# Three-layer CIN kernel in raw engine code: paired first layer, split-precision second layer over four engines, and third layer reduced through G

A Trainium2 kernel in raw Bass, reviewed for correctness before it was run.

## The reference

~~~python
import numpy as np
import jax
import jax.numpy as jnp
def _softmax(x, axis=-1):
    return jax.nn.softmax(x, axis=axis)
def _gelu(x):
    return jax.nn.gelu(x, approximate=True)
def _silu(x):
    return jax.nn.silu(x)
def _sigmoid(x):
    return jax.nn.sigmoid(x)
def _layernorm(x, axis=-1, eps=1e-05):
    m = jnp.mean(x, axis=axis, keepdims=True)
    v = jnp.var(x, axis=axis, keepdims=True)
    return (x - m) / jnp.sqrt(v + eps)
def _scatter_add(tgt, idx, src, axis=0):
    return tgt.at[idx].add(src)
def _segment_sum(src, seg, n):
    return jax.ops.segment_sum(src, seg, n)
kernel_name = 'mk_rec_standalone_d1_rec_r8_11a73a'
def setup_inputs(seed: int=0):
    np.random.seed(seed)
    _w = jnp.asarray
    def _rec_inputs():
        import jax
        import jax.numpy as jnp
        _rk = jax.random.key(seed)
        r_x = -0.000611745 + 1.00059 * jax.random.normal(jax.random.fold_in(_rk, 1), (512, 39, 16), jnp.float32)
        return r_x
    r_x = _rec_inputs()
    def _L0_rec_setup():
        import jax, jax.numpy as jnp
        import numpy as np
        F0 = 39
        CIN_SIZES = [128, 128, 128]
        B, D = (512, 16)
        def _cin_forward(x, weights, biases):
            x0 = x
            xk = x
            fields = [F0] + CIN_SIZES
            outs = []
            for idx, s in enumerate(CIN_SIZES):
                fk = fields[idx]
                w = weights[idx].reshape(F0, fk, s)
                out = jnp.einsum('bid,bjd,ijs->bsd', x0, xk, w) + biases[idx][None, :, None]
                outs.append(out)
                xk = out
            res = jnp.concatenate(outs[1:], axis=1)
            return jnp.sum(res, axis=-1)
        key = jax.random.key(seed)
        ks = jax.random.split(key, 7)
        fields = [F0] + CIN_SIZES
        inp = {'x': jax.random.normal(ks[0], (B, F0, D), dtype=jnp.float32)}
        for i, s in enumerate(CIN_SIZES):
            m = fields[i] * F0
            inp[f'w{i}'] = jax.random.normal(ks[1 + 2 * i], (m, s), dtype=jnp.float32) * (2.0 / (m + s)) ** 0.5
            inp[f'b{i}'] = jax.random.normal(ks[2 + 2 * i], (s,), dtype=jnp.float32) * 0.02
        return inp
    _L0_rec_all = _L0_rec_setup()
    _L0_rec_in = {k: v for k, v in _L0_rec_all.items() if k in ('w0', 'b0', 'w1', 'b1', 'w2', 'b2')}
    del _L0_rec_all
    return {'r_x': r_x, 'L0_rec_w0': _L0_rec_in['w0'], 'L0_rec_b0': _L0_rec_in['b0'], 'L0_rec_w1': _L0_rec_in['w1'], 'L0_rec_b1': _L0_rec_in['b1'], 'L0_rec_w2': _L0_rec_in['w2'], 'L0_rec_b2': _L0_rec_in['b2']}
def reference(r_x, L0_rec_w0, L0_rec_b0, L0_rec_w1, L0_rec_b1, L0_rec_w2, L0_rec_b2):
    import jax
    import jax.numpy as jnp
    def _L0_rec_ref(x, w0, b0, w1, b1, w2, b2):
        import jax, jax.numpy as jnp
        import numpy as np
        F0 = 39
        CIN_SIZES = [128, 128, 128]
        B, D = (512, 16)
        def _cin_forward(x, weights, biases):
            x0 = x
            xk = x
            fields = [F0] + CIN_SIZES
            outs = []
            for idx, s in enumerate(CIN_SIZES):
                fk = fields[idx]
                w = weights[idx].reshape(F0, fk, s)
                out = jnp.einsum('bid,bjd,ijs->bsd', x0, xk, w) + biases[idx][None, :, None]
                outs.append(out)
                xk = out
            res = jnp.concatenate(outs[1:], axis=1)
            return jnp.sum(res, axis=-1)
        return _cin_forward(x, [w0, w1, w2], [b0, b1, b2])
    y = _L0_rec_ref(r_x, L0_rec_w0, L0_rec_b0, L0_rec_w1, L0_rec_b1, L0_rec_w2, L0_rec_b2)
    return y
_drawn_inputs = setup_inputs
def setup_inputs(seed=0):
    import zlib
    import numpy as np
    out = dict(_drawn_inputs(seed))
    spreads = {}
    factors = {'L0_rec_b0': 3.951}
    for name, (base, spread) in spreads.items():
        noise = np.random.default_rng([zlib.crc32(name.encode()), seed]).standard_normal(out[name].shape)
        drawn = base * np.exp(spread * noise) if base else spread * noise
        out[name] = jnp.asarray(drawn.astype(out[name].dtype))
    for name, factor in factors.items():
        out[name] = (out[name] * factor).astype(out[name].dtype)
    return out
~~~

## The kernel

A first version; none has passed the check yet.

The kernel computes the three-layer interaction network on one core, working through 64 tiles of 128 (batch, d) positions in 16 groups. Layer 0 uses the symmetry of x_i·x_j, so 20 cyclic shifts replace 39×39 pairs. Layer 1 runs as three f32r matmuls on high and low halves; VectorE and ScalarE share the weighting by x, and GpSimd adds ScalarE's products. Layer 2 is summed over d first, by collecting G = h1ᵀ·(x masked per batch row), so that only 39 fp32 matmuls remain at the end.

~~~python
import concourse.bass as bass
from concourse import mybir
from contextlib import ExitStack
B, F, D, S = 512, 39, 16, 128
P = 128
N = B * D
NT = N // P
TG = 4
NG = NT // TG
GN = TG * P
BT = P // D
BG = TG * BT
SHIFTS = F // 2 + 1
SC = P // F
NCH = -(-SHIFTS // SC)
ROWS = [F * min(SC, SHIFTS - SC * c) for c in range(NCH)]
R = F * SC
QI = 4
NQ = -(-F // QI)
WIDE = [min(QI, F - QI * k) for k in range(NQ)]
NV = (NQ + 1) // 2
NS = NQ // 2
VOPS = sum(WIDE[0::2])
GQ = TG * NQ
GC = F + 1
RING = 3
PG = 2
FOLD = 5
ADDS = NS - 1
L0_AT = [4 * c + 5 for c in range(NCH)]
G_AT = 8
def build(nc, xt2, xn, w0p, w0q, w1, w2, b0, b1, b2, mask, ident, out):
    f32 = mybir.dt.float32
    f32r = mybir.dt.float32r
    ALU = mybir.AluOpType
    ACT = mybir.ActivationFunctionType
    ctx = ExitStack()
    with ctx:
        def sb(name, shape, dt=f32):
            return ctx.enter_context(nc.sbuf_tensor(name, shape, dt))
        def pb(name):
            return ctx.enter_context(nc.psum_tensor(name, [P, 512], f32))
        def sem(name):
            return ctx.enter_context(nc.semaphore(name))
        w0s = sb("w0s", [R, NCH, S])
        w1h = sb("w1h", [P, F * S], f32r)
        w1l = sb("w1l", [P, F * S], f32r)
        xa = [sb(f"xa{p}", [R, GN]) for p in range(2)]
        xb = sb("xb", [P, 2, NCH, GN])
        xg = [sb(f"xg{p}", [P, TG, F]) for p in range(2)]
        xs = [sb(f"xs{p}", [P, TG, 2, F]) for p in range(2)]
        z = [sb(f"z{p}", [R, GN]) for p in range(2)]
        h0h = [sb(f"h0h{p}", [P, GN], f32r) for p in range(2)]
        h0l = [sb(f"h0l{p}", [P, GN], f32r) for p in range(2)]
        acc = [sb(f"acc{p}", [P, QI * S]) for p in range(2)]
        prod = sb("prod", [P, NS, QI * S])
        psum_q = [sb(f"sumq{p}", [P, QI * S]) for p in range(2)]
        h1 = sb("h1", [P, S])
        h1h = sb("h1h", [P, S], f32r)
        h1l = sb("h1l", [P, S], f32r)
        xblk = [sb(f"xblk{p}", [P, 2, GC, BT], f32r) for p in range(2)]
        gg = [sb(f"gg{p}", [P, GC, BG]) for p in range(2)]
        G = sb("G", [P, NG, GC, BG])
        b0c = sb("b0c", [P, 1])
        b2c = sb("b2c", [P, 1])
        b2d = sb("b2d", [P, 1])
        b1r = sb("b1r", [P, S])
        msk = sb("msk", [P, BT])
        idn = sb("idn", [P, P])
        one = sb("one", [P, 1])
        STG = -(-F * S // (GC * BG))
        w1f = G[:, NG - STG:NG, :, :].rearrange("p g c b -> p (g c b)")[:, 0:F * S]
        w0a = G[0:R, 0:1, :, :].rearrange("p g c b -> p (g c b)")[:, 0:NCH * S].rearrange("p (c s) -> p c s", c=NCH)
        w0b = G[0:R, 1:2, :, :].rearrange("p g c b -> p (g c b)")[:, 0:NCH * S].rearrange("p (c s) -> p c s", c=NCH)
        y2s, y1s = acc
        osb = prod
        bankv = [pb(f"bankv{n}") for n in range(RING)]
        banks = [pb(f"banks{n}") for n in range(RING)]
        bankh = pb("bankh")
        bankg = pb("bankg")
        s_const = sem("const_loaded")
        s_w0in = sem("w0_loaded")
        s_w1in = [sem(f"w1_loaded{n}") for n in range(2)]
        s_w2in = sem("w2_loaded")
        s_x = [sem(f"x_loaded{p}") for p in range(2)]
        s_xp = [sem(f"x_pairs_loaded{p}") for p in range(2)]
        s_w0 = sem("w0_summed")
        s_w1h = sem("w1_rounded")
        s_w1l = sem("w1_split")
        s_b2 = sem("b2_scaled")
        s_z = sem("pairs_ready")
        s_l0 = sem("pairs_used")
        s_h0h = sem("h0_rounded")
        s_h0l = sem("h0_split")
        s_t = sem("quad_ready")
        s_v = sem("quad_summed")
        s_s = sem("quad_multiplied")
        s_q = sem("products_summed")
        s_f = sem("tile_folded")
        s_xs = sem("x_split")
        s_xk = sem("blocks_ready")
        s_mk = sem("blocks_cleared")
        s_g = sem("g_ready")
        s_ge = sem("g_copied")
        s_gs = [sem(f"g_stored{p}") for p in range(2)]
        s_y = sem("y2_ready")
        s_yc = sem("y2_copied")
        s_yt = sem("y_turned")
        s_yo = sem("y_copied")
        s_out = sem("y_stored")
        w2v = xb[:, :, :, :].rearrange("p a c n -> p (a c n)")[:, 0:F * S]
        block = ctx.enter_context(nc.Block())
        def bodies(eng, body):
            body(0, True, False)
            with eng.Fori(1, NG // PG - 1) as r:
                body(r, False, False)
            body(NG // PG - 1, False, True)
        @block.sync
        def _(sp):
            def load_pairs(col, p):
                x0 = xt2[0:F, bass.ds(col, GN)]
                for s in range(SC):
                    sp.dma_start(xa[p][s * F:(s + 1) * F, :], x0).then_inc(s_xp[p], 16)
                    n = NCH if SC * (NCH - 1) + s < SHIFTS else NCH - 1
                    sp.dma_start(xb[s * F:(s + 1) * F, p, 0:n, :],
                                 bass.AP(x0.tensor, x0.offset + s * N, [[N, F], [SC * N, n], [1, GN]])
                                 ).then_inc(s_xp[p], 16)
            def load_columns(tile, p):
                sp.dma_start(xg[p][:, :, :], xn[:, bass.ds(tile, TG), :]).then_inc(s_x[p], 16)
            for p in range(PG):
                load_pairs(p * GN, p)
                load_columns(p * TG, p)
            def body(r, first, last):
                for p in range(PG):
                    g = r * PG + p
                    col, tile, before = (v if isinstance(v, int) else sp.snap(v)
                                         for v in ((g + 2) * GN, (g + 1) * TG, g - 1))
                    if not last:
                        sp.wait_ge(s_z, (g + 1) * NCH)
                        load_pairs(col, p)
                    elif p == 0:
                        sp.wait_ge(s_z, NG * NCH)
                        sp.dma_start(w2v, w2).then_inc(s_w2in, 16)
                    if first and p == 0:
                        continue
                    if first:
                        sp.wait_ge(s_w1l, NQ)
                        sp.wait_ge(s_w1h, NQ)
                        sp.wait_ge(s_w0, 1)
                    sp.wait_ge(s_ge, g * TG)
                    sp.dma_start(G[:, bass.ds(before, 1), :, :], gg[1 - p][:, :, :]).then_inc(s_gs[1 - p], 16)
                    if not (last and p == PG - 1):
                        load_columns(tile, 1 - p)
            bodies(sp, body)
            sp.wait_ge(s_ge, NT)
            sp.dma_start(G[:, NG - 1:NG, :, :], gg[(NG - 1) % 2][:, :, :]).then_inc(s_gs[(NG - 1) % 2], 16)
            for bt in range(B // P):
                sp.wait_ge(s_yo, bt + 1)
                sp.dma_start(out[bt * P:(bt + 1) * P, :], osb[:, bt, 0:2 * S]).then_inc(s_out, 16)
            sp.wait_ge(s_out, 16 * (B // P))
        @block.scalar
        def _(act):
            act.dma_start(w0a, w0p).then_inc(s_w0in, 16)
            act.dma_start(w0b, w0q).then_inc(s_w0in, 16)
            half = F * S // 2 // 512 * 512
            act.dma_start(w1f[:, 0:half], w1[:, 0:half]).then_inc(s_w1in[0], 16)
            act.dma_start(b0c[:, :], b0).then_inc(s_const, 16)
            act.dma_start(b2c[:, :], b2).then_inc(s_const, 16)
            act.dma_start(b1r[:, :], b1.partition_broadcast(P)).then_inc(s_const, 16)
            act.dma_start(msk[:, :], mask).then_inc(s_const, 16)
            act.dma_start(idn[:, :], ident).then_inc(s_const, 16)
            act.dma_start(w1f[:, half:F * S], w1[:, half:F * S]).then_inc(s_w1in[1], 16)
            def round_h0(g, p):
                act.wait_ge(s_l0, (g + 1) * NCH)
                nc.scalar.activation(h0h[p][:, :], bankh[:, :], ACT.Identity,
                                     bias=b0c[:, 0:1]).then_inc(s_h0h, 1)
            def copy_g(t, q, p):
                act.wait_ge(s_g, t + 1)
                nc.scalar.activation(gg[p][:, :, q * BT:(q + 1) * BT],
                                     bankg[:, 0:GC * BT].rearrange("p (c b) -> p c b", b=BT),
                                     ACT.Copy).then_inc(s_ge, 1)
            act.wait_ge(s_const, 16 * 5)
            nc.scalar.mul(b2d[:, :], b2c[:, :], float(D)).then_inc(s_b2, 1)
            round_h0(0, 0)
            for k in range(NQ):
                lo, hi = QI * S * k, QI * S * k + S * WIDE[k]
                act.wait_ge(s_w1in[hi > half], 16)
                nc.scalar.activation(w1h[:, lo:hi], w1f[:, lo:hi], ACT.Copy).then_inc(s_w1h, 1)
            def body(r, first, last):
                for p in range(PG):
                    g = r * PG + p
                    act.wait_ge(s_x[p], (r + 1) * 16)
                    for q in range(TG):
                        t = g * TG + q
                        ti = p * TG + q
                        for n in range(NS):
                            k = 2 * n + 1
                            act.wait_ge(s_t, g * GQ + (q * NQ + k + 1))
                            if not (first and ti == 0):
                                act.wait_ge(s_q, t * ADDS + (max(n, 1) - ADDS))
                            bank = banks[n % RING]
                            for m in range(WIDE[k]):
                                i = QI * k + m
                                a = nc.scalar.activation(prod[:, n, m * S:(m + 1) * S],
                                                         bank[:, m * S:(m + 1) * S], ACT.Copy,
                                                         scale=xg[p][:, q, i:i + 1])
                            a.then_inc(s_s, 1)
                            if q == TG - 1 and n == 0 and not (last and p == PG - 1):
                                round_h0(g + 1, 1 - p)
                        if not (first and ti == 0):
                            pt = p if q else 1 - p
                            if q == 1 and not (first):
                                act.wait_ge(s_gs[p], r * 16)
                            copy_g(t - 1, (q - 1) % TG, pt)
            bodies(act, body)
            copy_g(NT - 1, TG - 1, (NG - 1) % 2)
            act.wait_ge(s_gs[0], 16 * (NG // 2))
            act.wait_ge(s_gs[1], 16 * (NG // 2))
            nc.scalar.activation(y1s[:, :].rearrange("p (g b) -> p g b", b=BG), G[:, :, F, :],
                                 ACT.Copy).then_inc(s_yc, 1)
            act.wait_ge(s_y, 1)
            act.wait_ge(s_b2, 1)
            nc.scalar.activation(y2s[:, :], bankh[:, :], ACT.Identity, bias=b2d[:, 0:1]).then_inc(s_yc, 1)
        @block.vector
        def _(dve):
            def pairs(g, c, p):
                nc.vector.tensor_tensor(z[c % 2][0:ROWS[c], :], xa[p][0:ROWS[c], :],
                                        xb[0:ROWS[c], p, c, :], ALU.mult).then_inc(s_z, 1)
            def split_h0(g, p):
                dve.wait_ge(s_h0h, g + 1)
                nc.vector.scalar_tensor_tensor(out=h0l[p][:, :], in0=bankh[:, :], scalar=b0c[:, 0:1],
                                               in1=h0h[p][:, :].bitcast(f32), op0=ALU.add,
                                               op1=ALU.subtract).then_inc(s_h0l, 1)
            def fold(t, a):
                dve.wait_ge(s_q, (t + 1) * ADDS)
                dve.wait_ge(s_v, (t + 1) * VOPS)
                s4 = acc[a]
                nc.vector.tensor_tensor(s4[:, :], s4[:, :], psum_q[a][:, :], ALU.add).then_inc(s_f, 1)
                dve.wait_ge(s_f, t * FOLD + 1)
                nc.vector.tensor_tensor(s4[:, 0:2 * S], s4[:, 0:2 * S], s4[:, 2 * S:4 * S],
                                        ALU.add).then_inc(s_f, 1)
                dve.wait_ge(s_f, t * FOLD + 2)
                nc.vector.tensor_tensor(h1[:, :], s4[:, 0:S], s4[:, S:2 * S], ALU.add).then_inc(s_f, 1)
                dve.wait_ge(s_f, t * FOLD + 3)
                if not (isinstance(t, int) and t == 0):
                    dve.wait_ge(s_g, t)
                nc.vector.tensor_copy(h1h[:, :], h1[:, :]).then_inc(s_f, 1)
                dve.wait_ge(s_f, t * FOLD + 4)
                nc.vector.tensor_tensor(h1l[:, :], h1[:, :], h1h[:, :].bitcast(f32),
                                        ALU.subtract).then_inc(s_f, 1)
            dve.wait_ge(s_w0in, 32)
            nc.vector.tensor_tensor(w0s[:, :, :], w0a, w0b, ALU.add).then_inc(s_w0, 1)
            dve.wait_ge(s_xp[0], 16 * 2 * SC)
            for c in range(NCH):
                if c >= 2:
                    dve.wait_ge(s_l0, c - 1)
                pairs(0, c, 0)
            dve.wait_ge(s_const, 16 * 5)
            split_h0(0, 0)
            for k in range(NQ):
                lo, hi = QI * S * k, QI * S * k + S * WIDE[k]
                dve.wait_ge(s_w1h, k + 1)
                nc.vector.tensor_tensor(w1l[:, lo:hi], w1f[:, lo:hi], w1h[:, lo:hi].bitcast(f32),
                                        ALU.subtract).then_inc(s_w1l, 1)
            def body(r, first, last):
                for p in range(PG):
                    g = r * PG + p
                    dve.wait_ge(s_x[p], (r + 1) * 16)
                    for q in range(TG):
                        t = g * TG + q
                        ti = p * TG + q
                        a = ti % 2
                        done = 0
                        for n in range(NV):
                            k = 2 * n
                            dve.wait_ge(s_t, g * GQ + (q * NQ + k + 1))
                            bank = bankv[n % RING]
                            for m in range(WIDE[k]):
                                i = QI * k + m
                                part = acc[a][:, m * S:(m + 1) * S]
                                tq = bank[:, m * S:(m + 1) * S]
                                x = xg[p][:, q, i:i + 1]
                                if n == 0 and m == 0:
                                    ins = nc.vector.scalar_tensor_tensor(out=part, in0=tq, scalar=x, in1=b1r[:, :],
                                                                         op0=ALU.mult, op1=ALU.add)
                                elif n == 0:
                                    ins = nc.vector.tensor_scalar(part, tq, x, None, ALU.mult)
                                else:
                                    dve.wait_ge(s_v, t * VOPS + (done - QI + 1))
                                    ins = nc.vector.scalar_tensor_tensor(out=part, in0=tq, scalar=x, in1=part,
                                                                         op0=ALU.mult, op1=ALU.add)
                                ins.then_inc(s_v, 1)
                                done += 1
                            v = q * NV + n
                            if not (last and p == PG - 1):
                                if v % 2 == 0 and v // 2 < NCH:
                                    c = v // 2
                                    if c == 0:
                                        if p == 0:
                                            dve.wait_ge(s_xp[1], (r + 1) * 16 * 2 * SC)
                                        else:
                                            dve.wait_ge(s_xp[0], (r + 2) * 16 * 2 * SC)
                                    dve.wait_ge(s_l0, (g + 1) * NCH + (c - 1 if c >= 2 else 0))
                                    pairs(g + 1, c, 1 - p)
                                if v == 16:
                                    split_h0(g + 1, 1 - p)
                            if n == 2 and not (first and ti == 0):
                                fold(t - 1, 1 - a)
            bodies(dve, body)
            fold(NT - 1, (NT - 1) % 2)
            for bt in range(B // P):
                dve.wait_ge(s_yt, bt + 1)
                nc.vector.tensor_copy(osb[:, bt, 0:2 * S], bankv[bt % 2][:, 0:2 * S]).then_inc(s_yo, 1)
        @block.gpsimd
        def _(pool):
            for p in range(2):
                nc.gpsimd.memset(xblk[p][:, :, :, :].bitcast(f32), 0.0).then_inc(s_mk, 1)
            nc.gpsimd.memset(one[:, :], 1.0).then_inc(s_mk, 1)
            pool.wait_ge(s_mk, 3)
            pool.wait_ge(s_const, 16 * 5)
            for p in range(2):
                nc.gpsimd.tensor_copy(xblk[p][:, 0, F, :], msk[:, :]).then_inc(s_mk, 1)
            def blocks(t, q, p, a):
                nc.gpsimd.tensor_tensor(
                    xblk[a][:, :, 0:F, :], xs[p][:, q, :, :].unsqueeze(3).broadcast_to([P, 2, F, BT]),
                    msk[:, :].unsqueeze(1).unsqueeze(1).broadcast_to([P, 2, F, BT]), ALU.mult).then_inc(s_xk, 1)
            def body(r, first, last):
                for p in range(PG):
                    g = r * PG + p
                    pool.wait_ge(s_x[p], (r + 1) * 16)
                    nc.gpsimd.tensor_tensor(xs[p][:, :, 0, :].bitcast(f32r), xg[p][:, :, :],
                                            one[:, :].unsqueeze(2).broadcast_to([P, TG, F]),
                                            ALU.mult).then_inc(s_xs, 1)
                    pool.wait_ge(s_xs, 2 * g + 1)
                    nc.gpsimd.tensor_tensor(xs[p][:, :, 1, :], xg[p][:, :, :], xs[p][:, :, 0, :],
                                            ALU.subtract).then_inc(s_xs, 1)
                    for q in range(TG):
                        t = g * TG + q
                        ti = p * TG + q
                        a = ti % 2
                        for n in range(1, NS):
                            w = S * WIDE[2 * n + 1]
                            pool.wait_ge(s_s, t * NS + (n + 1))
                            if n == 1:
                                if not (first and ti < 2):
                                    pool.wait_ge(s_f, t * FOLD + (1 - 2 * FOLD))
                                nc.gpsimd.tensor_tensor(psum_q[a][:, :], prod[:, 0, :], prod[:, 1, :],
                                                        ALU.add).then_inc(s_q, 1)
                            else:
                                pool.wait_ge(s_q, t * ADDS + (n - 1))
                                nc.gpsimd.tensor_tensor(psum_q[a][:, 0:w], psum_q[a][:, 0:w], prod[:, n, 0:w],
                                                        ALU.add).then_inc(s_q, 1)
                            if n == 2:
                                if q == 0:
                                    pool.wait_ge(s_xs, 2 * g + 2)
                                if first and ti < 2:
                                    pool.wait_ge(s_mk, 5)
                                else:
                                    pool.wait_ge(s_g, t - 1)
                                blocks(t, q, p, a)
            bodies(pool, body)
        @block.tensor
        def _(pe):
            def layer0(g, c):
                pe.wait_ge(s_z, g * NCH + (c + 1))
                nc.tensor.matmul(bankh[:, :], w0s[0:ROWS[c], c, :], z[c % 2][0:ROWS[c], :],
                                 start=(c == 0), stop=(c == NCH - 1)).then_inc(s_l0, 1)
            def into_g(t, a):
                pe.wait_ge(s_f, (t + 1) * FOLD)
                pe.wait_ge(s_xk, t + 1)
                if not (isinstance(t, int) and t == 0):
                    pe.wait_ge(s_ge, t)
                def xk(half):
                    return xblk[a][:, half, :, :].rearrange("p c b -> p (c b)")
                o = bankg[:, 0:GC * BT]
                nc.tensor.matmul(o, h1h[:, :], xk(0), start=True, stop=False)
                nc.tensor.matmul(o, h1h[:, :], xk(1), start=False, stop=False)
                nc.tensor.matmul(o, h1l[:, :], xk(0), start=False, stop=True).then_inc(s_g, 1)
            pe.wait_ge(s_w0, 1)
            for c in range(NCH):
                layer0(0, c)
            def body(r, first, last):
                for p in range(PG):
                    g = r * PG + p
                    for q in range(TG):
                        t = g * TG + q
                        ti = p * TG + q
                        for k in range(NQ):
                            w = S * WIDE[k]
                            n = k // 2
                            if q == 0 and k == 0:
                                pe.wait_ge(s_h0l, g + 1)
                            if first and ti == 0:
                                pe.wait_ge(s_w1l, k + 1)
                            if k % 2 == 0:
                                if n >= RING:
                                    pe.wait_ge(s_v, t * VOPS + sum(WIDE[0:k - 2 * RING + 1:2]))
                                elif not (first and ti == 0):
                                    last_n = n + RING if n + RING < NV else n
                                    pe.wait_ge(s_v, t * VOPS + (sum(WIDE[0:2 * last_n + 1:2]) - VOPS))
                                bank = bankv[n % RING]
                            else:
                                if n >= RING:
                                    pe.wait_ge(s_s, t * NS + (n - RING + 1))
                                elif not (first and ti == 0):
                                    last_n = n + RING if n + RING < NS else n
                                    pe.wait_ge(s_s, t * NS + (last_n + 1 - NS))
                                bank = banks[n % RING]
                            c0 = QI * S * k
                            hh, hl = h0h[p][:, q * P:(q + 1) * P], h0l[p][:, q * P:(q + 1) * P]
                            nc.tensor.matmul(bank[:, 0:w], hh, w1h[:, c0:c0 + w], start=True, stop=False)
                            nc.tensor.matmul(bank[:, 0:w], hh, w1l[:, c0:c0 + w], start=False, stop=False)
                            nc.tensor.matmul(bank[:, 0:w], hl, w1h[:, c0:c0 + w], start=False,
                                             stop=True).then_inc(s_t, 1)
                            u = q * NQ + k
                            if u in L0_AT and not (last and p == PG - 1):
                                c = L0_AT.index(u)
                                if c == 0:
                                    pe.wait_ge(s_h0l, g + 1)
                                layer0(g + 1, c)
                            if k == G_AT and not (first and ti == 0):
                                into_g(t - 1, (ti - 1) % 2)
            bodies(pe, body)
            into_g(NT - 1, (NT - 1) % 2)
            pe.wait_ge(s_gs[0], 16 * (NG // 2))
            pe.wait_ge(s_gs[1], 16 * (NG // 2))
            pe.wait_ge(s_w2in, 16)
            for i in range(F):
                mm = nc.tensor.matmul(bankh[:, :], w2v[:, i * S:(i + 1) * S], G[:, :, i, :],
                                      start=(i == 0), stop=(i == F - 1))
            mm.then_inc(s_y, 1)
            for bt in range(B // P):
                if bt >= 2:
                    pe.wait_ge(s_yo, bt - 1)
                if bt == 0:
                    pe.wait_ge(s_yc, 2)
                nc.tensor.transpose(bankv[bt % 2][:, 0:S], y1s[:, bt * P:(bt + 1) * P], idn[:, :])
                nc.tensor.transpose(bankv[bt % 2][:, S:2 * S], y2s[:, bt * P:(bt + 1) * P],
                                    idn[:, :]).then_inc(s_yt, 1)
def kernel(r_x, L0_rec_w0, L0_rec_b0, L0_rec_w1, L0_rec_b1, L0_rec_w2, L0_rec_b2):
    import numpy as np
    import concourse.bacc as bacc
    from concourse.bass_utils import run_bass_kernel_spmd
    x = np.asarray(r_x)
    xt = x.transpose(1, 0, 2).reshape(F, N)
    w0 = np.asarray(L0_rec_w0).reshape(F, F, S)
    w0p = np.zeros((R, NCH, S), w0.dtype)
    w0q = np.zeros((R, NCH, S), w0.dtype)
    i = np.arange(F)
    for k in range(SHIFTS):
        c, r = divmod(k, SC)
        w0p[r * F:(r + 1) * F, c] = w0[i, (i + k) % F]
        if k:
            w0q[r * F:(r + 1) * F, c] = w0[(i + k) % F, i]
    arrays = {
        "xt2": np.concatenate([xt, xt[:SC * NCH]], axis=0),
        "xn": x.reshape(NT, BT, F, D).transpose(1, 3, 0, 2).reshape(P, NT, F),
        "w0p": w0p,
        "w0q": w0q,
        "w1": np.asarray(L0_rec_w1).reshape(F, S, S).transpose(1, 0, 2).reshape(S, F * S),
        "w2": np.asarray(L0_rec_w2).reshape(F, S, S).transpose(1, 0, 2).reshape(S, F * S),
        "b0": np.asarray(L0_rec_b0).reshape(S, 1),
        "b1": np.asarray(L0_rec_b1).reshape(S),
        "b2": np.asarray(L0_rec_b2).reshape(S, 1),
        "mask": np.kron(np.eye(BT, dtype=np.float32), np.ones((D, 1), np.float32)),
        "ident": np.eye(P, dtype=np.float32),
    }
    nc = bacc.Bacc("TRN2", target_bir_lowering=False, num_devices=1)
    ins, args = {}, []
    for name, a in arrays.items():
        ins[f"in_{name}"] = np.ascontiguousarray(a)
        args.append(nc.dram_tensor(f"in_{name}", a.shape, mybir.dt.from_np(a.dtype), kind="ExternalInput").ap())
    args.append(nc.dram_tensor("out_y", (B, 2 * S), mybir.dt.float32, kind="ExternalOutput").ap())
    build(nc, *args)
    r = run_bass_kernel_spmd(nc, [ins], core_ids=[0])
    return r.results[0]["out_y"]
~~~

## The check

The check is the build for the chip, then a run in the instruction-level simulator with its race detector on. The run must end, and the outputs must be finite and agree with the reference within bounds. The ways it can end:

A. it passes
B. a data race: two accesses to the same memory (SBUF, PSUM or DRAM) that nothing orders, a PSUM bank conflict among them
C. a semaphore race: a wait that different increments can meet, or an increment or clear that is not ordered with a wait and can change what the wait sees
D. deadlock or hang: instructions wait on each other for ever, whether the build finds the cycle, the simulator stops, or the run times out
E. NaN or inf turns up in an output or on the way
F. wrong values: finite, but they differ from the reference by more than the check allows
G. a read of memory that was never written or still holds another tile's data, or an access out of bounds
H. the build refuses the kernel: no space, an operand or instruction that the hardware rules do not allow, or a check of the builder such as low-precision accumulation
I. the chip stops the program with an error

## The review, before the run

**Space.** The SBUF tensors add up to 210,640 bytes per partition. G takes 81,920, w1h and w1l 39,936, and xb 28,672. The Trainium skill's SBUF page leaves about 208 KiB (212,992), so they fit with roughly 2 KB spare. PSUM is 3+3+1+1 = 8 banks.

**Layer 1 banks.** VOPS is 20 and NS is 5.
- bankv at k=6 waits for `sum(WIDE[0:1:2])` = 4 VectorE operations, and at k=8 for 8.
- Across tiles, n=0, 1, 2 wait for t·20−4, t·20 and t·20−8. These are the last users of each ring slot.
- banks use the same scheme through `s_s`, with last_n = 3, 4, 2.
- VectorE alone reads bankv and ScalarE alone reads banks, so neither pair collides.

**bankh.** VectorE's `split_h0` waits on `s_h0h`, so it reads after ScalarE. PE restarts the bank only after `s_h0l >= g+1`. z is reused after `s_l0` reaches (g+1)·7 + c−1.

Pairs are made after u = 0, 4, 8, 12, 16, 20, 24 and used at u = 5, 9, …, 29, so no wait closes a cycle.

**acc, fold, h1.** In-place sums wait for `done - QI + 1`, the operation four earlier. A fold makes five `s_f` increments, and each dependent step waits. h1h is rewritten only after `s_g >= t`. psum_q is reused after fold(t−2)'s first operation, `t * FOLD + (1 - 2 * FOLD)`.

**prod.** ScalarE waits for `s_q` = (t−1)·4 + max(n,1), exactly the Pool addition that read that slice.

**xblk, bankg, gg.**
- `blocks` waits for into_g(t−2) through `s_g >= t-1`. The first two tiles wait for all five `s_mk`.
- into_g waits on `s_ge >= t`.
- gg is rewritten after `s_gs[p] >= r*16`, which covers r earlier stores of that parity. Each parity ends at 8 stores, 128.

**Loads.** xg is refilled after `s_ge >= g*TG`; that implies fold, blocks and the ScalarE work of the old group have ended. xa and xb are refilled after `s_z >= (g+1)*NCH`. Six DMAs share `s_xp[p]`, but the wait takes the full 96 per load, and the next load starts later. `s_const` is awaited at 80 for five DMAs.

**Aliases.**
- w0a, w0b and w1f lie in G. The first store, at g=1, waits on `s_w0`, `s_w1h` and `s_w1l`.
- w2v lies in xb and is loaded after `s_z` = 112.
- y1s and y2s reuse acc after the chain fold(63) → `s_g` → copy_g(63). osb reuses prod after fold(63) saw all 256 additions.

**Tail of the loop.** At g=14 SP blocks on `s_z >= 112` before storing group 13. VectorE gets there with data loaded in SP's body 13, so there is no deadlock. into_g, copy_g and fold each run 64 times.

**Indices and reads.** The highest xt2 row is 38+1+18 = 57 of 60. Chunk 6 reads 78 rows, so the unloaded third block is untouched. All 40 columns of xblk are set before use.

**Maths.** F is odd, so shifts 0–19 cover each unordered pair once, and k=0 adds no second weight. b1 enters once per position, b2 is scaled by 16, and the y1 column comes from the mask. Dropping low×low leaves a negligible error.

**Least trusted.** The f32r operands depend on build rules: every producer writes f32r, except that xblk's zeros come from `memset(...bitcast(f32), 0.0)`, and Pool writes f32r outputs. Zero is exact, so values do not suffer; only a strict build check would object.

Two smaller doubts remain. `bass.AP(x0.tensor, x0.offset + s * N, ...)` must carry the register offset. The store into `G[:, bass.ds(before, 1), :, :]` has an extra size-one dimension. Neither contradicts anything else in the code.

A 0.63, B 0.06, C 0.02, D 0.03, E 0.01, F 0.07, G 0.02, H 0.15, I 0.01

Forecast: A

## The result

The version passed the check.

## Why

No earlier try and no run with a part left out is shown. The pass says that the whole holds; the reasons below are read from the code, and every slip named here is not run.

**PSUM rings.** Five VectorE quads share three banks. Within a tile, `sum(WIDE[0:k - 2 * RING + 1:2])` gives 4 at k=6 and 8 at k=8, the end of the bank's previous reader. Across tiles, `last_n = n + RING if n + RING < NV else n` picks quads 3, 4 and 2, so the waits are t·20−4, t·20 and t·20−8. Using n itself for n=1 would wait only for t·20−12, and PE could write bank 1 while VectorE still reads quad n=4 of the tile before.

**bankh.** ScalarE rounds, VectorE splits after `dve.wait_ge(s_h0h, g + 1)`, and PE restarts after `pe.wait_ge(s_h0l, g + 1)`. The first wait supplies h0h and also keeps the two readers out of one bank at the same time.

**z with an odd count.** NCH is 7, so chunk 6 of one group and chunk 0 of the next both use `z[0]`. Chunks 0 and 1 wait for the full (g+1)·7 layer-0 matmuls. By then VectorE has also passed split_h0 of group g, whose `s_h0h` wait stands behind the same seven matmuls, so the order does not hang on this wait alone.

**h1h and h1l.** In fold(t), `dve.wait_ge(s_g, t)` holds the copy until the t-th into_g has finished. PE's issue order gives the same: through `s_q`, fold(t) also waits for quad k=9 of tile t, which PE issues after into_g(t−1), and matmuls complete in program order.

**Pool chain.** prod slices wait on (t−1)·4 + max(n,1). psum_q waits on the first operation of fold(t−2). xblk waits on `s_g >= t - 1`, which is into_g(t−2). xs needs no wait of its own. The `s_g` waits during group g+1 cover into_g of group g's last tile, and that into_g waited on `s_xk` for the last read of xs.

**Shared memory.** The raw w0 and w1 sit in G. SP waits on `s_w1l`, `s_w1h` and `s_w0` before the first store into G, which targets group 0, where `w0a` lies. w2v lands in xb only after `sp.wait_ge(s_z, NG * NCH)`, when all 112 products are done.

**End of the loop.** SP waits at g=14 for `s_z` = 112 before it stores group 13. VectorE makes those last products in group 14 from columns and pairs loaded in SP's body for g=13, so it needs nothing behind that wait. ScalarE needs the store of group 13 only in group 15.

**DMA counts.** Each wait on `s_xp` takes all 96 of a load's six increments. The next load on that semaphore is issued only after the products of the earlier one.

**Values.** Shifts 1–19 give 741 = 39·38/2 unordered pairs, and shift 0 has no second weight. Splitting both operands keeps the high×high, high×low and low×high terms.

**Not settled.** The result does not show how much error margin is left, nor which of the waits are needed rather than merely sufficient. It does show that the build takes the f32r operands, the bitcast memset and the register-held offsets.

## On a chip

The pass leaves open the timing of a chip run and how closely silicon's f32r matmuls follow the simulator's rounding, so the numeric margin there is unknown. No skill page describes f32r rounding. For PSUM, the Trainium skill's page "PSUM — Partial Sum Buffer" says that two engines in one bank and quadrant raise an error on the chip; by the code's waits, no bank is open to two engines at once.

## The review in hindsight

The forecast was right. The deciding step was working the ring waits out across tiles: "n=0, 1, 2 wait for t·20−4, t·20 and t·20−8", together with the check that the semaphore wait at g=14 closes no cycle. Those are the places where a plausible formula could be off by one slot.

One real gap is the buffer xs. The review never says why Pool may write `xs[p]` again two groups later. Program order on Pool need not be relied on; the order also runs through `s_xk` to PE and back through `s_g`. The buffer is safe, but a line was owed.

Build refusal carried 0.15, mostly on f32r producers and `memset(...bitcast(f32), 0.0)`. No printed text states such a rule, so that doubt could not be closed by reading, and naming it the least trusted place was fair.

## What to carry to other kernels

When a ring of banks does not divide the number of uses per tile, work out the previous user of every slot across the tile boundary, and turn it into a semaphore value with real numbers. Where large buffers lend their space to staging data, find the first store that overwrites it and the wait in front. When several DMAs share one semaphore, check that each wait takes the full sum and that the next load cannot start earlier: the Trainium skill's page "DMA: Bandwidth & Descriptors" says that an intermediate value does not tell which bytes have landed.
